# A change to a kernel

A Trainium2 kernel in raw Bass. Each change is traced through the code before it is run; then its result is given, and at the end why.

## The inputs

From the reference program:

~~~python
kernel_name = 'mk_seq_preln_d1_jaxref_r4_762ed8'
~~~

The reference program's inputs, by name, type and shape:

~~~text
L0_attn_x: float32 [8, 512, 256]
L0_attn_fWin: float32 [256, 1160]
L0_attn_fconvw: float32 [4, 1, 640]
L0_attn_fconvb: float32 [640]
L0_attn_fdtb: float32 [8]
L0_attn_fAlog: float32 [8]
L0_attn_fD: float32 [8]
L0_attn_fnormw: float32 [512]
L0_attn_fWout: float32 [512, 256]
L0_attn_bWin: float32 [256, 1160]
L0_attn_bconvw: float32 [4, 1, 640]
L0_attn_bconvb: float32 [640]
L0_attn_bdtb: float32 [8]
L0_attn_bAlog: float32 [8]
L0_attn_bD: float32 [8]
L0_attn_bnormw: float32 [512]
L0_attn_bWout: float32 [512, 256]
L0_attn_Wo: float32 [512, 256]
L0_attn_bo: float32 [256]
L0_ffn_W: float32 [256, 256]
L0_ffn_b: float32 [256]
L0_ffn_V_r: float32 [256, 32]
L0_ffn_C: float32 [256, 32]
~~~

## The kernel

This version passes the check below. Parts that the changes do not touch are left out, as marked.

~~~python
from contextlib import ExitStack
import concourse.bass as bass
from concourse import mybir
F32 = mybir.dt.float32
F32R = mybir.dt.float32r
ALU = mybir.AluOpType
ACT = mybir.ActivationFunctionType
P = 128
NB, T, D = 8, 512, 256
DI, NS, NH, HP = 512, 64, 8, 64
KW = 4
DPROJ = 2 * DI + 2 * NS + NH
Q = 128
NC = T // Q
KD = D // P
KI = DI // P
RANK = 32
EPS = 1e-5
A_FLOOR = -88.0
PIECES = 3
# ... lines 21 to 32 stand in the diff
LAST = ["1bt", "1x0", "1x1", "1x2", "1x3", "1s0", "1s1", "0ss", "0o0", "0o1", "1s2", "1o0", "1o1"]
assert len(LOOP) % 2 == 0
def misc_use(phase, it, name):
    if phase == "start":
        n = START.index(name)
# ... lines 38 to 43 left out
def build(nc, x, consts, selcol, win, convw, convb, dtb, alog, dskip, normw, woutT, wo, bo, ffT, ffb, vrT, cT, out):
    with ExitStack() as ctx:
        def sb(name, shape, dt=F32):
            return ctx.enter_context(nc.sbuf_tensor(name, shape, dt))
        def sem(name):
            return ctx.enter_context(nc.semaphore(name))
        cst = sb("cst", [P, 4, P])
# ... lines 51 to 53 left out
        w_hi = sb("w_hi", [P, 2, KD, DPROJ - NH], F32R)
        w_lo = sb("w_lo", [P, 2, KD, DPROJ - NH], F32R)
# ... lines 56 to 61 left out
        dsk = sb("dsk", [P, 2, KI])
        nw = sb("nw", [P, 2, KI])
        wc = sb("wc", [P, 2, KI, D])
        wff = sb("wff", [P, KD, D])
        bo_sb = sb("bo_sb", [P, D])
        ffb_sb = sb("ffb_sb", [P, D])
        xin = sb("xin", [P, NC, D])
        xres = sb("xres", [P, NC, D])
# ... lines 70 to 91 left out
        ot = sb("ot", [P, NC, D])
# ... lines 93 to 109 left out
        bs = sb("bs", [P, NH, T])
# ... lines 111 to 113 left out
        yg = sb("yg", [P, 2, KI, T])
        sq = sb("sq", [P, 2, T])
        sqsum = sb("sqsum", [P, T])
        flat = "p a t -> p (a t)"
        NW = DPROJ - NH
# ... lines 119 to 129 stand in the diff
        pj, py, mi = banks("pj", 3), banks("py", 2), banks("mi", 2)
        gm, = banks("gm", 1)
        tail_t, tail_f = [pj[1], pj[2], py[1], gm], [py[0], pj[0], mi[0], mi[1]]
        def ring(name, n=2):
            return [sem(f"{name}_full{i}") for i in range(n)], [sem(f"{name}_free{i}") for i in range(n)]
        pj_full, pj_free = ring("pj", 3)
        py_full, py_free = ring("py")
        mi_full, mi_free = ring("mi")
        (passed, i_loaded, c_loaded, v_loaded, f_loaded, setup_done, wdt_hi_ready, wdt_lo_ready, a_exp, x_loaded,
# ... lines 139 to 142 left out
         otb_ready, out_stored) = (sem(n) for n in (
            "passed i_loaded c_loaded v_loaded f_loaded setup_done wdt_hi_ready wdt_lo_ready a_exp x_loaded "
            "ln1_stats ln1_mv ln1_ve ln1_rstd xn_ready xnt_hi_ready xres_ready na_ready e_ready u_ready ln_ready "
            "r_ready al_ready s_ready wd_ready w_ready conv_first bc_ready "
# ... lines 147 to 152 stand in the diff
        end_ready = sem("end_ready")
        rows_stored, decays_ready, decays_stored = sem("rows_stored"), sem("decays_ready"), sem("decays_stored")
        bs_loaded = [sem(f"bs_loaded{p}") for p in range(KI)]
        es_loaded = [sem(f"es_loaded{p}") for p in range(KI)]
        rows_dram = nc.dram_tensor("rows_dram", (2, 2, NH, T), F32, kind="Internal").ap()
        sq_added = sem("sq_added")
        decayed, bounded = sem("decayed"), sem("bounded")
        gm_full, gm_ready = sem("gm_full"), sem("gm_ready")
        conv_step = [None, sem("conv_step1"), sem("conv_step2")]
        end_mixed, end_sums, end_ms, end_rms, end_res, end_stats, end_mv, end_var, end_rstd, end_shift = (sem(n) for n in (
            "end_mixed end_sums end_ms end_rms end_res end_stats end_mv end_var end_rstd end_shift").split())
# ... lines 164 to 174 stand in the diff
            return n % 3, b * (2 * NT // 3) + n // 3
        def py_use(b, d, p):
            n = KI * d + p
            return n % 2, b * KI + n // 2
        def alone(eng):
            eng.sem_inc(passed, 1)
# ... lines 181 to 218 stand in the diff
                    sp.dma_start(dst, bcm[NS:P, d, :]).then_inc(cc_loaded[d], 16)
            def put_rows(phase, it, b, d):
                bank, used = misc_use(phase, it, f"{d}ST")
                sp.wait_ge(mi_free[bank], used + 2)
                alone(sp)
                for c in range(NC):
                    sp.dma_start(rows_dram[d, 0, :, Q * c:Q * c + Q], s_rows[NH * c:NH * c + NH, d, 0, :]).then_inc(rows_stored, 16)
            def put_decays(b, d):
                sp.wait_ge(decays_ready, 2 * b + d + 1)
                alone(sp)
                for c in range(NC):
                    sp.dma_start(rows_dram[d, 1, :, Q * c:Q * c + Q], s_rows[NH * c:NH * c + NH, d, 1, :]).then_inc(decays_stored, 16)
            def pair_done(b, d, p):
                if not (isinstance(b, int) and b == d == 0):
                    bank, used = py_use(b - 1 + d, 1 - d, p)
# ... lines 234 to 239 stand in the diff
                pair_done(b, d, p)
                sp.dma_start(bs[:, 2 * p:2 * p + 2, :], rows_dram[d, 0, 2 * p:2 * p + 2, :].partition_broadcast(P)).then_inc(bs_loaded[p], 16)
            def repeat_decays(b, d, p):
# ... lines 243 to 246 left out
                for e2 in range(2):
                    sp.dma_start(es[HP * e2:HP * e2 + HP, p, LATER[d]],
                                 rows_dram[d, 1, 2 * p + e2, LATER[d]].partition_broadcast(HP)).then_inc(es_loaded[p], 16)
            def store(phase, it, b, c):
                bank, used = misc_use(phase, it, f"f{c}")
                sp.wait_ge(mi_free[bank], used + 2)
                alone(sp)
                sp.dma_start(out[b, Q * c:Q * c + Q, :], ot[:, c, :]).then_inc(out_stored, 16)
            def load_x(phase, it, b):
                bank, used = misc_use(phase, it, "a1")
                sp.wait_ge(mi_full[bank], used + 1)
                alone(sp)
                sp.dma_start(xin[:], x[b].rearrange("(c p) d -> p c d", p=P)).then_inc(x_loaded, 16)
            def load_residual(b):
                sp.wait_ge(xn2_ready, NC * b)
# ... lines 262 to 293 stand in the diff
                put_rows("loop", it, it + 1, 0)
                copy_c(it + 1, 0)
                repeat_heads(it + 1, 0, 0)
                put_decays(it + 1, 0)
                repeat_heads(it + 1, 0, 1)
# ... lines 299 to 312 left out
                copy_c(it + 1, 1)
                repeat_heads(it + 1, 1, 1)
                repeat_decays(it + 1, 1, 0)
                repeat_decays(it + 1, 1, 1)
                repeat_heads(it + 1, 1, 2)
# ... lines 318 to 323 stand in the diff
            for c in range(NC):
                sp.wait_ge(end_out, c + 1)
                sp.dma_start(out[NB - 1, Q * c:Q * c + Q, :], ot[:, c, :]).then_inc(out_stored, 16)
            sp.wait_ge(out_stored, 16 * NC * NB + 1)
        @block.tensor
        def _(pe):
            def misc(phase, it, name):
                bank, used = misc_use(phase, it, name)
                pe.wait_ge(mi_free[bank], used + 1)
                return mi[bank], mi_full[bank]
            def fold(n):
                if n == 0:
                    pe.wait_ge(g_loaded, 16 * 6)
# ... lines 337 to 346 left out
            def norm_transposed(phase, it, b):
# ... lines 348 to 353 left out
            def released(phase, it, name):
                bank, used = misc_use(phase, it, name)
                pe.wait_ge(mi_free[bank], used + 2)
            def wait_xnt(phase, it):
                for k in range(KD):
                    released(phase, it, f"a{k}")
                alone(pe)
            def three_passes(ps, hi, lo):
                for k in range(KD):
                    pe.matmul(ps[:], hi(k), xnt_hi[:, k, :], start=(k == 0), stop=False)
                    pe.matmul(ps[:], hi(k), xnt_lo[:, k, :], start=False, stop=False)
                    mm = pe.matmul(ps[:], lo(k), xnt_hi[:, k, :], start=False, stop=(k == KD - 1))
# ... lines 366 to 378 stand in the diff
                    mm = pe.matmul(ps[:], wdt_both[:, k, :], xnt_lo[:, k, :], start=False, stop=(k == KD - 1))
                mm.then_inc(full, 1)
            def dt_transposed(phase, it):
                released(phase, it, "dtm")
# ... lines 383 to 388 left out
            def sums(phase, it, b, d):
# ... lines 390 to 394 left out
            def s_transposed(phase, it, b, d):
                released(phase, it, f"{d}S")
                ps, full = misc(phase, it, f"{d}ST")
                alone(pe)
                pe.transpose(ps[0:NCH, 0:Q], s_all[:, d, 0].rearrange("p c h -> p (c h)"), ident).then_inc(full, 1)
# ... lines 400 to 518 left out
            def reversed_scan(phase, it, b, nxt):
# ... lines 520 to 565 left out
                if more:
                    project(nxt, 0, 6)
                if not more:
                    last_sums(b, 0)
                if more:
# ... lines 571 to 595 stand in the diff
                state(phase, it, b, 0, 1)
                state(phase, it, b, 0, 2)
# ... lines 598 to 610 stand in the diff
                sums(phase, it, b, 1)
                intra(b, 0, 1)
                project(b, 1, 3)
                s_transposed(phase, it, b, 1)
# ... lines 615 to 627 stand in the diff
                    feed(phase, it, 0)
                    feed(phase, it, 1)
# ... lines 630 to 634 left out
                    feed(phase, it, 3)
                inter(phase, it, b, 0, 3)
# ... lines 637 to 659 stand in the diff
                forward_scan("loop", it, it + 1, it)
# ... lines 661 to 683 left out
        def _(act):
            def misc(phase, it, name):
# ... lines 686 to 695 stand in the diff
                nc.scalar.activation(wdt_both[:], wdt, ACT.Copy).then_inc(wdt_hi_ready, 1)
                act.wait_ge(v_loaded, 16 * 8)
                nc.scalar.activation(arow[:], arow[:], ACT.Exp).then_inc(a_exp, 1)
            def fold(n):
                d, t = divmod(n, KI)
                if n == 0:
                    act.wait_ge(f_loaded, 16 * 8)
                ps, free = misc("start", 0, f"w{n}")
                nc.scalar.activation(wc[:, d, t, :], ps[:, 0:D], ACT.Copy, scale=nw[:, d, t:t + 1]).then_inc(free, 1)
            def norm_high(phase, it, k):
                ps, _ = misc(phase, it, f"a{k}")
                nc.scalar.activation(xnt_hi[:, k, :], ps[:], ACT.Copy).then_inc(xnt_hi_ready, 1)
            def dt_bias(phase, it):
                if phase == "loop":
                    act.wait_ge(out_stored, 16 * NC * it + 1)
                ps, free = misc(phase, it, "dtm")
                nc.scalar.activation(dt_t, ps[0:4 * NH, :], ACT.Identity, bias=dtb_sb[:, 0:1]).then_inc(free, 1)
            def soft_exp(b):
                act.wait_ge(na_ready, b + 1)
                nc.scalar.activation(e[:], na[:], ACT.Exp).then_inc(e_ready, 1)
            def soft_log(b):
                act.wait_ge(u_ready, b + 1)
                nc.scalar.activation(lnu[:], u1[:], ACT.Ln).then_inc(ln_ready, 1)
            def row_copy(phase, it, d):
                ps, free = misc(phase, it, f"{d}ST")
                nc.scalar.activation(s_rows[:, d, 0, :], ps[0:NCH, 0:Q], ACT.Copy).then_inc(free, 1)
            def row_decays(phase, it, d):
                bank, used = misc_use(phase, it, f"{d}ST")
                act.wait_ge(mi_free[bank], used + 2)
                nc.scalar.activation(s_rows[:, d, 1, :], s_rows[:, d, 0, :], ACT.Exp).then_inc(decays_ready, 1)
            def conv_start(b, d, t):
# ... lines 727 to 733 left out
            def conv_end(b, d, t):
# ... lines 735 to 740 left out
            def gate(b, d, t):
                bank, used = pj_use(b, d, t)
                act.wait_ge(pj_full[bank], used + 1)
                nc.scalar.activation(sz[:, d, t - NCONV, :], pj[bank][:], ACT.Silu).then_inc(pj_free[bank], 1)
# ... lines 745 to 759 left out
            def decay(b, d, h):
                act.wait_ge(bounded, NH * (2 * b + d) + h + 1)
                nc.scalar.activation(bs[:, h, :], bs[:, h, :], ACT.Exp, scale=-1.0).then_inc(decayed, 1)
            def square(phase, it, b, d, t):
                u = 2 * b + d
                act.wait_ge(yg_ready, KI * u + t + 1)
                if t == 0 and phase == "loop":
                    bank, used = misc_use(phase, it, f"{1 - d}ss")
                    act.wait_ge(mi_full[bank], used + 1)
# ... lines 769 to 773 left out
                nc.scalar.activation(to, yg[:, d, t, :], ACT.Square).then_inc(sq_step, 1)
# ... lines 775 to 778 left out
            def norm1_scale(b, c):
                act.wait_ge(ln1_shift, b + 1)
                nc.scalar.activation(xin[:, c, :], xin[:, c, :], ACT.Identity, bias=shift1[:, c:c + 1],
                                     scale=rstd1[:, c:c + 1]).then_inc(xn_ready, 1)
# ... lines 783 to 789 left out
            def last_square(b, t):
                act.wait_ge(yg_ready, KI * (2 * b + 1) + t + 1)
                nc.scalar.activation(last_squares[:, t, :], yg[:, 1, t, :], ACT.Square).then_inc(last_sq, 1)
# ... lines 793 to 796 left out
            def last_copy(c):
# ... lines 798 to 800 left out
                nc.scalar.activation(xn2t[:, c % 2], tail_t[c][:, 0:D].rearrange("p (k n) -> p k n", k=KD),
                                     ACT.Copy).then_inc(end_copied, 1)
            def conv_ends(b, d, *tiles):
                for t in tiles:
                    conv_end(b, d, t)
            def gates(b, d, *tiles):
                for t in tiles:
                    gate(b, d, t)
            def reversed_scan(phase, it, b, nxt):
# ... lines 810 to 858 left out
                if more:
# ... lines 860 to 867 left out
                    gate(nxt, 0, 7)
# ... lines 869 to 871 left out
                    square(phase, it, b, 1, 3)
# ... lines 873 to 898 stand in the diff
                bound(b, 0, 3)
# ... lines 900 to 912 stand in the diff
                conv_start(b, 1, 3)
                row_copy(phase, it, 1)
# ... lines 915 to 921 left out
                row_decays(phase, it, 1)
# ... lines 923 to 931 stand in the diff
                    norm1_scale(b + 1, 0)
                    norm1_scale(b + 1, 1)
                conv_start(b, 1, 4)
                conv_end(b, 1, 1)
# ... lines 936 to 939 left out
                conv_end(b, 1, 2)
                conv_end(b, 1, 3)
                gate(b, 1, 5)
                gate(b, 1, 6)
# ... lines 944 to 968 stand in the diff
                forward_scan("loop", it, it + 1)
# ... lines 970 to 978 left out
        def _(dve):
            for s in (*pj_free, *py_free, *mi_free):
                dve.sem_inc(s, 1)
            for s in (m_ready, c2_ready):
                dve.sem_inc(s, 2)
            dve.sem_inc(out_stored, 1)
            def misc(phase, it, name):
                bank, used = misc_use(phase, it, name)
                dve.wait_ge(mi_full[bank], used + 1)
                return mi[bank], mi_free[bank]
            def setup():
                dve.memset(wdt[:, :, 2 * NH:P], 0.0)
                dve.memset(dtb_sb[:], 0.0)
                dve.memset(halves[:], -0.5).then_inc(setup_done, 1)
# ... lines 993 to 1003 stand in the diff
                                  ALU.subtract).then_inc(wdt_lo_ready, 1)
                dve.wait_ge(a_exp, 1)
                dve.tensor_scalar(abc[:], arow[:].unsqueeze(1).broadcast_to([P, NC, 2 * NH]), -1.0, None,
                                  ALU.mult)
# ... lines 1008 to 1015 stand in the diff
                alone(dve)
                dve.bn_aggr(mv1[:, c, :], st1[:, c, :]).then_inc(ln1_mv, 1)
            def norm_low(phase, it, b, k):
                ps, free = misc(phase, it, f"a{k}")
                dve.wait_ge(xnt_hi_ready, KD * b + k + 1)
                dve.tensor_tensor(xnt_lo[:, k, :], ps[:], xnt_hi[:, k, :].bitcast(F32), ALU.subtract).then_inc(free, 1)
            def soft_in(phase, it):
                ps, free = misc(phase, it, "dtt")
                parts = ps[:, 0:4 * NCH].rearrange("p (c l n) -> p c n l", c=NC, l=2)
                dve.tensor_reduce(v[:], parts, mybir.AxisListType.X, ALU.add).then_inc(free, 1)
            def soft_abs(phase, it):
                bank, used = misc_use(phase, it, "dtt")
                dve.wait_ge(mi_free[bank], used + 2)
                dve.scalar_tensor_tensor(na[:], v[:], -1.0, v[:], ALU.mult, ALU.min).then_inc(na_ready, 1)
            def soft_one(b):
                dve.wait_ge(e_ready, b + 1)
                dve.tensor_scalar(u1[:], e[:], 1.0, None, ALU.add).then_inc(u_ready, 1)
            def soft_du(b):
                dve.wait_ge(u_ready, b + 1)
                dve.tensor_scalar(du[:], u1[:], -1.0, None, ALU.add).then_inc(du_ready, 1)
            def soft_dd(b):
                dve.wait_ge(du_ready, b + 1)
                dve.scalar_tensor_tensor(dd[:], du[:], 0.0, du[:], ALU.is_equal, ALU.add).then_inc(dd_ready, 1)
            def soft_rq(b):
                dve.wait_ge(dd_ready, b + 1)
                dve.reciprocal(rq[:], dd[:]).then_inc(rq_ready, 1)
            def soft_ratio(b):
                dve.wait_ge(ln_ready, b + 1)
                dve.wait_ge(rq_ready, b + 1)
                dve.tensor_tensor(r1[:], lnu[:], rq[:], ALU.mult).then_inc(r1_ready, 1)
            def soft_fill(b):
                dve.wait_ge(r1_ready, b + 1)
                dve.scalar_tensor_tensor(r2[:], du[:], 0.0, r1[:], ALU.is_equal, ALU.add).then_inc(r2_ready, 1)
            def soft_log1p(b):
                dve.wait_ge(r2_ready, b + 1)
                dve.tensor_tensor(r3[:], r2[:], e[:], ALU.mult).then_inc(r_ready, 1)
            def dt_value(b, d):
                cols = slice(NH * d, NH * d + NH)
                dve.wait_ge(r_ready, b + 1)
                dve.scalar_tensor_tensor(dt[:, d], v[:, :, cols], 0.0, r3[:, :, cols], ALU.max, ALU.add).then_inc(dt_ready[d], 1)
            def dt_decay(b, d):
                cols = slice(NH * d, NH * d + NH)
                dve.wait_ge(dt_ready[d], b + 1)
                dve.tensor_tensor(adt[:, d], dt[:, d], abc[:, :, cols], ALU.mult).then_inc(adt_ready[d], 1)
            def dt_floor(b, d):
                dve.wait_ge(adt_ready[d], b + 1)
                dve.tensor_scalar(al[:, d], adt[:, d], A_FLOOR, None, ALU.max).then_inc(al_ready, 1)
            def s_copy(phase, it, d):
                ps, free = misc(phase, it, f"{d}S")
                dve.tensor_copy(s_all[:, d].rearrange("p s c h -> p (s c h)"), ps[:, 0:2 * NCH]).then_inc(free, 1)
            def s_copied(phase, it, d):
                bank, used = misc_use(phase, it, f"{d}S")
                dve.wait_ge(mi_free[bank], used + 2)
            def s_neg(phase, it, d):
                s_copied(phase, it, d)
                dve.tensor_scalar(neg_s[:, d], s_all[:, d, 0].rearrange("p c h -> p (c h)"), -1.0, None,
                                  ALU.mult).then_inc(s_ready, 1)
            def s_rest(phase, it, d):
                s_copied(phase, it, d)
                s, end = (s_all[:, d, i].rearrange("p c h -> p (c h)") for i in range(2))
                dve.tensor_tensor(wd[:, d], end, s, ALU.subtract).then_inc(wd_ready, 1)
            def conv(b, d, t, s):
# ... lines 1078 to 1081 left out
                if s == 1:
                    dve.wait_ge(conv_first, NCONV * u + t + 1)
                else:
                    dve.wait_ge(conv_step[s - 1], NCONV * u + t + 1)
# ... lines 1086 to 1088 left out
            def convs(b, d, t):
                for s in range(1, KW):
                    conv(b, d, t, s)
            def x_tokens(phase, it, d, j):
                ps, free = misc(phase, it, f"{d}x{j}")
                c = ORDER[d][j]
                dve.tensor_tensor(xdt[:, c, :].rearrange("p (h q) -> p h q", h=NH), ps[:].rearrange("p (h q) -> p h q", h=NH),
                                  dt[:, d, c, :].unsqueeze(2).broadcast_to([P, NH, HP]), ALU.mult).then_inc(free, 1)
# ... lines 1097 to 1125 left out
            def gate(b, d, p):
                bank, used = py_use(b, d, p)
                dve.wait_ge(py_free[bank], used + 2)
                dve.tensor_tensor(yg[:, d, p, :], yg[:, d, p, :], sz[:, d, p, :], ALU.mult).then_inc(yg_ready, 1)
# ... lines 1130 to 1187 left out
            def reversed_scan(phase, it, b, nxt):
# ... lines 1189 to 1260 left out
                if more:
                    conv(nxt, 0, 4, 3)
                outputs(b, 1, 3)
                if not more:
                    gate(b, 1, 3)
            def forward_scan(phase, it, b, last):
# ... lines 1267 to 1274 stand in the diff
                dt_decay(b, 1)
                if ahead:
                    norm1_bn(b + 1, 0)
# ... lines 1278 to 1336 left out
                conv(b, 1, 2, 2)
                weights(phase, it, b, 0, 7)
                conv(b, 1, 3, 1)
                conv(b, 1, 3, 2)
# ... lines 1341 to 1349 stand in the diff
                if more:
                    feed(phase, it, last, 2)
                conv(b, 1, 4, 1)
                if more:
                    feed(phase, it, last, 3)
                conv(b, 1, 4, 2)
                conv(b, 1, 4, 3)
# ... lines 1357 to 1392 stand in the diff
                reversed_scan("loop", it, it, it + 1)
# ... lines 1394 to 1409 left out
        def _(pool):
            def keep_x(b):
                pool.wait_ge(r_loaded, 16 * (b + 1))
                pool.tensor_tensor(xres[:], xres[:], bo_sb[:].unsqueeze(1).broadcast_to([P, NC, D]), ALU.add).then_inc(xres_ready, 1)
# ... lines 1414 to 1443 left out
            def mean_square(phase, it, d):
                bank, used = misc_use(phase, it, f"{d}ss")
                pool.wait_ge(mi_free[bank], used + 2)
# ... lines 1447 to 1449 left out
            def decayed_x(phase, it, b, d, j):
# ... lines 1451 to 1453 left out
                pool.wait_ge(mi_free[bank], used + 2)
# ... lines 1455 to 1457 left out
                pool.tensor_tensor(xw[:, j, :].rearrange(hq, h=NH), xdt[:, c, :].rearrange(hq, h=NH),
                                   w_end[:, d, o:o + NH].unsqueeze(2).broadcast_to([P, NH, HP]), ALU.mult).then_inc(xw_ready, 1)
# ... lines 1460 to 1462 left out
            def decayed_state(phase, it, b, d, j):
# ... lines 1464 to 1466 left out
                pool.wait_ge(mi_free[bank], used + 2)
                o = ORDER[d][j] * NH
                pool.tensor_tensor(hs[:].rearrange("p r (e q) -> p (r e) q", e=2),
                                   hst[:, j - 1].rearrange("p r (e q) -> p (r e) q", e=2),
                                   e_end[:, d, o:o + NH].unsqueeze(2).broadcast_to([P, NH, HP]), ALU.mult).then_inc(hs_ready, 1)
            def gate(b, d, p):
                bank, used = py_use(b, d, p)
                pool.wait_ge(py_free[bank], used + 2)
                pool.tensor_tensor(yg[:, d, p, :], yg[:, d, p, :], sz[:, d, p, :], ALU.mult).then_inc(yg_ready, 1)
# ... lines 1476 to 1579 left out
def _arrays(inputs):
# ... lines 1581 to 1584 left out
    consts = np.zeros((P, 4, P), np.float32)
# ... lines 1586 to 1621 left out
~~~

## The check

Each version is built for the chip and then run in the instruction-level simulator with its race detector on. The run must end, and the outputs must be finite and agree with the reference within bounds. A version can fail by a data race, a semaphore race, a deadlock, NaN or inf, wrong values, a read of memory that it has not written, or a refusal by the build. The simulator fills memory that was never written with NaN and refuses most reads of bytes that still belong to an earlier tile.

## Change 1, to the kernel above

~~~diff
--- before.py
+++ after.py
@@ -21,12 +21,12 @@
 COLS = [2 * DI] + [DI + P * t for t in range(KI)] + [P * t for t in range(KI)]
 NCONV = 1 + KI
 NT = len(COLS)
+WIN = [slice(DI, 2 * DI + 2 * NS), slice(0, DI)]
 ORDER = [list(range(NC)), list(reversed(range(NC)))]
 LATER = [slice(Q, T), slice(0, T - Q)]
 FFN = ["t0", "t1", "f0", "f1", "t2", "t3", "f2", "f3"]
-START = (["a0", "a1", "dtm", "dtt", "0S", "0ST"]
-         + ["w0", "w1", "0bt", "0x0", "w2", "0x1", "0x2", "0x3", "w3", "0s0", "w4", "0s1", "0s2", "w5", "w6",
-     "1S", "1ST", "w7", "w8"])
+START = (["a0", "a1", "dtm", "dtt", "w0", "w1", "0S", "0ST", "w2", "w3", "w4", "w5", "w6", "w7", "w8"]
+         + ["0bt", "0x0", "0x1", "0x2", "0x3", "0s0", "0s1", "0s2", "1S", "1ST"])
 LOOP = ["1bt", "1x0", "1x1", "1x2", "1x3", "a0", "a1", "1s0", "1s1", "dtm", "dtt", "0ss", "0o0", "0o1",
         "1s2", "0S", "0ST", "0bt", "0x0", "0x1", "0x2", "0x3", "0s0", "1ss", "0s1", "0s2", "1o0", "1o1",
         "1S", "1ST", "t0", "t1", "f0", "f1", "t2", "t3", "f2", "f3"]
@@ -119,11 +119,11 @@
         raw_w = [[yg[:, 0].rearrange(flat)[:, 0:NW], yg[:, 1].rearrange(flat)[:, 0:NW]],
                  [xs[:, 1].rearrange(flat)[:, 0:NW], sz[:, 1].rearrange(flat)[:, 0:NW]]]
         wdt = hs[:, 0:KD, :]
-        raw_woutT = yg[:, 1]
-        raw_wo = xres[:]
-        raw_ffT = ot[:, 2:4, :]
+        raw_woutT = bs[:, 0:KI, :]
+        raw_wo = bs[:, KI:KI + 2, :].rearrange("p a (b n) -> p (a b) n", b=2)
+        raw_ffT = bs[:, KI + 2, :].rearrange("p (k n) -> p k n", k=KD)
         LOW = slice(HP, HP + RANK)
-        raw_vrT, raw_cT = ot[LOW, 0, :], ot[LOW, 1, :]
+        raw_vrT, raw_cT = bs[LOW, KI + 3, 0:D], bs[LOW, KI + 3, D:2 * D]
         last_squares = xs[:, 0]
         def banks(name, n):
             return [ctx.enter_context(nc.psum_tensor(f"{name}{i}", [P, T], F32)) for i in range(n)]
@@ -147,6 +147,7 @@
             "xs_ready xw_ready m_ready c2_ready hs_ready yg_ready sq_step sqsum_ready ms_ready rms_ready "
             "ln2_stats ln2_mv ln2_ve ln2_rstd xn2_ready otb_ready out_stored").split())
         last_sq = sem("last_sq")
+        wff_ready = sem("wff_ready")
         du_ready, dd_ready, rq_ready, r1_ready, r2_ready = (sem(n) for n in "du_ready dd_ready rq_ready r1_ready r2_ready".split())
         dt_ready, adt_ready = [sem("dt_ready_f"), sem("dt_ready_b")], [sem("adt_ready_f"), sem("adt_ready_b")]
         res_step = sem("res_step")
@@ -164,11 +165,12 @@
         end_turned, end_copied, end_fed, end_bias, end_out, end_added = (sem(n) for n in (
             "end_turned end_copied end_fed end_bias end_out end_added").split())
         g_loaded = sem("g_loaded")
+        x_first = [sem(f"x_first{c}") for c in range(NC)]
         r_loaded = sem("r_loaded")
         ln1_shift, ln2_shift = sem("ln1_shift"), sem("ln2_shift")
-        w_loaded = [sem("w_loaded_f"), sem("w_loaded_b")]
-        w_hi_ready = [sem("w_hi_ready_f"), sem("w_hi_ready_b")]
-        w_lo_ready = [sem("w_lo_ready_f"), sem("w_lo_ready_b")]
+        w_loaded = [[sem(f"w_loaded_{s}{g}") for g in range(2)] for s in "fb"]
+        w_hi_ready = [[sem(f"w_hi_ready_{s}{g}") for g in range(2)] for s in "fb"]
+        w_lo_ready = [[sem(f"w_lo_ready_{s}{g}") for g in range(2)] for s in "fb"]
         cc_loaded = [sem("cc_loaded_f"), sem("cc_loaded_b")]
         def pj_use(b, d, t):
             n = NT * d + t
@@ -181,38 +183,44 @@
         block = ctx.enter_context(nc.Block())
         @block.sync
         def _(sp):
-            def load_win(d):
-                for k in range(KD):
-                    sp.dma_start(raw_w[d][k], win[d][P * k:P * k + P, 0:NW]).then_inc(w_loaded[d], 16)
-            sp.dma_start(xin[:], x[0].rearrange("(c p) d -> p c d", p=P)).then_inc(x_loaded, 16)
-            sp.dma_start(cst[:], consts).then_inc(i_loaded, 16)
-            load_win(0)
-            for d in range(2):
-                sp.dma_start(wdt[:, :, NH * d:NH * d + NH],
-                             win[d][:, NW:DPROJ].rearrange("(k p) n -> p k n", p=P)).then_inc(c_loaded, 16)
-            for d in range(2):
+            def load_first(c):
+                sp.dma_start(xin[:, c, :], x[0, Q * c:Q * c + Q, :]).then_inc(x_first[c], 16)
+            def load_consts():
+                sp.dma_start(cst[:], consts).then_inc(i_loaded, 16)
+            def load_win(d, g, k):
+                sp.dma_start(raw_w[d][k][:, WIN[g]], win[d][P * k:P * k + P, WIN[g]]).then_inc(w_loaded[d][g], 16)
+            def load_dt():
+                sp.wait_ge(setup_done, 1)
+                for d in range(2):
+                    sp.dma_start(wdt[:, :, NH * d:NH * d + NH],
+                                 win[d][:, NW:DPROJ].rearrange("(k p) n -> p k n", p=P)).then_inc(c_loaded, 16)
+            def load_small(d):
+                if d == 0:
+                    sp.wait_ge(setup_done, 1)
                 sp.dma_start(cw[:, d], convw[d]).then_inc(v_loaded, 16)
                 sp.dma_start(cb[:, d], convb[d]).then_inc(v_loaded, 16)
-                if d == 0:
-                    sp.wait_ge(setup_done, 1)
                 sp.dma_start(dtb_sb[NH * d:NH * d + NH, :], dtb[d].rearrange("(h o) -> h o", o=1)).then_inc(v_loaded, 16)
                 sp.dma_start(arow[:, NH * d:NH * d + NH], alog[d].partition_broadcast(P)).then_inc(v_loaded, 16)
-            load_win(1)
-            for d in range(2):
-                sp.dma_start(nw[:, d], normw[d]).then_inc(f_loaded, 16)
-                for e2 in range(2):
-                    sp.dma_start(dsk[HP * e2:HP * e2 + HP, d, :],
-                                 dskip[d][e2].partition_broadcast(HP)).then_inc(f_loaded, 16)
-            sp.dma_start(bo_sb[:], bo.partition_broadcast(P)).then_inc(f_loaded, 16)
-            sp.dma_start(ffb_sb[:], ffb.partition_broadcast(P)).then_inc(f_loaded, 16)
-            sp.dma_start(raw_wo, wo.rearrange("(m p) n -> p m n", p=P)).then_inc(g_loaded, 16)
-            sp.dma_start(raw_ffT, ffT.rearrange("(k p) n -> p k n", p=P)).then_inc(g_loaded, 16)
-            sp.dma_start(raw_vrT, vrT).then_inc(g_loaded, 16)
-            sp.dma_start(raw_cT, cT).then_inc(g_loaded, 16)
-            sp.wait_ge(w_lo_ready[0], KD)
-            for d in range(2):
-                sp.dma_start(raw_woutT[:, 2 * d:2 * d + 2, :],
-                             woutT[d].rearrange("(m p) n -> p m n", p=P)).then_inc(g_loaded, 16)
+            def load_rest():
+                for d in range(2):
+                    sp.dma_start(nw[:, d], normw[d]).then_inc(f_loaded, 16)
+                    for e2 in range(2):
+                        sp.dma_start(dsk[HP * e2:HP * e2 + HP, d, :],
+                                     dskip[d][e2].partition_broadcast(HP)).then_inc(f_loaded, 16)
+                sp.dma_start(bo_sb[:], bo.partition_broadcast(P)).then_inc(f_loaded, 16)
+                sp.dma_start(ffb_sb[:], ffb.partition_broadcast(P)).then_inc(f_loaded, 16)
+            def load_fold(d):
+                if d == 0:
+                    sp.dma_start(raw_wo, wo.rearrange("(m p) n -> p m n", p=P)).then_inc(g_loaded, 16)
+                if d < 2:
+                    sp.dma_start(raw_woutT[:, 2 * d:2 * d + 2, :],
+                                 woutT[d].rearrange("(m p) n -> p m n", p=P)).then_inc(g_loaded, 16)
+                else:
+                    sp.dma_start(raw_ffT, ffT.rearrange("(k p) n -> p k n", p=P)).then_inc(g_loaded, 16)
+                    sp.dma_start(raw_vrT, vrT).then_inc(g_loaded, 16)
+                    sp.dma_start(raw_cT, cT).then_inc(g_loaded, 16)
+            def load_residual0():
+                sp.dma_start(xres[:], x[0].rearrange("(c p) d -> p c d", p=P)).then_inc(r_loaded, 16)
             def copy_c(b, d):
                 sp.wait_ge(bc_ready, 2 * b + d + 1)
                 for dst in (cc[0:NS, d, :], cc[NS:P, d, :], cz[0:NS, :]):
@@ -234,6 +242,11 @@
                     sp.wait_ge(py_full[bank], used + 1)
                     alone(sp)
             def repeat_heads(b, d, p):
+                if isinstance(b, int) and b == d == p == 0:
+                    for n in range(2 * KI + 1):
+                        bank, used = misc_use("start", 0, f"w{n}")
+                        sp.wait_ge(mi_full[bank], used + 1)
+                    sp.wait_ge(wff_ready, 1)
                 if p == 0:
                     sp.wait_ge(rows_stored, 16 * NC * (2 * b + d + 1))
                     alone(sp)
@@ -262,32 +275,51 @@
                 sp.wait_ge(otb_ready, b)
                 alone(sp)
                 sp.dma_start(xres[:], x[b].rearrange("(c p) d -> p c d", p=P)).then_inc(r_loaded, 16)
-            load_x("start", 0, 1)
-            copy_c(0, 0)
-            put_rows("start", 0, 0, 0)
-            repeat_heads(0, 0, 0)
-            put_decays(0, 0)
-            repeat_decays(0, 0, 0)
-            repeat_heads(0, 0, 1)
-            repeat_decays(0, 0, 1)
-            repeat_heads(0, 0, 2)
-            repeat_decays(0, 0, 2)
-            repeat_heads(0, 0, 3)
-            repeat_decays(0, 0, 3)
-            bank, used = misc_use("start", 0, f"w{2 * KI - 1}")
-            sp.wait_ge(mi_full[bank], used + 1)
-            sp.dma_start(xres[:], x[0].rearrange("(c p) d -> p c d", p=P)).then_inc(r_loaded, 16)
-            copy_c(0, 1)
-            put_rows("start", 0, 0, 1)
-            repeat_heads(0, 1, 0)
-            put_decays(0, 1)
-            repeat_decays(0, 1, 0)
-            repeat_heads(0, 1, 1)
-            repeat_decays(0, 1, 1)
-            repeat_heads(0, 1, 2)
-            repeat_decays(0, 1, 2)
-            repeat_heads(0, 1, 3)
-            repeat_decays(0, 1, 3)
+            def opening():
+                load_first(0)
+                load_first(1)
+                load_first(2)
+                load_first(3)
+                load_consts()
+                load_win(0, 0, 0)
+                load_win(0, 0, 1)
+                load_dt()
+                load_small(0)
+                load_small(1)
+                load_win(0, 1, 0)
+                load_win(0, 1, 1)
+                load_rest()
+                load_fold(0)
+                load_fold(1)
+                load_fold(2)
+                load_win(1, 0, 0)
+                load_win(1, 0, 1)
+                load_win(1, 1, 0)
+                load_win(1, 1, 1)
+                load_residual0()
+                load_x("start", 0, 1)
+                copy_c(0, 0)
+                put_rows("start", 0, 0, 0)
+                repeat_heads(0, 0, 0)
+                put_decays(0, 0)
+                repeat_decays(0, 0, 0)
+                repeat_heads(0, 0, 1)
+                repeat_decays(0, 0, 1)
+                repeat_heads(0, 0, 2)
+                repeat_decays(0, 0, 2)
+                repeat_heads(0, 0, 3)
+                repeat_decays(0, 0, 3)
+                copy_c(0, 1)
+                put_rows("start", 0, 0, 1)
+                repeat_heads(0, 1, 0)
+                put_decays(0, 1)
+                repeat_decays(0, 1, 0)
+                repeat_heads(0, 1, 1)
+                repeat_decays(0, 1, 1)
+                repeat_heads(0, 1, 2)
+                repeat_decays(0, 1, 2)
+                repeat_heads(0, 1, 3)
+                repeat_decays(0, 1, 3)
             def turn(it, more):
                 if more:
                     load_x("loop", it, it + 2)
@@ -318,6 +350,7 @@
                 repeat_heads(it + 1, 1, 3)
                 repeat_decays(it + 1, 1, 2)
                 repeat_decays(it + 1, 1, 3)
+            opening()
             with sp.Fori(0, NB - 2) as it:
                 turn(it, True)
             turn(NB - 2, False)
@@ -366,13 +399,15 @@
                 return mm
             def project(b, d, t):
                 bank, used = pj_use(b, d, t)
-                if isinstance(b, int) and b == t == 0 and d == 1:
-                    pe.wait_ge(w_lo_ready[1], KD)
+                if isinstance(b, int) and b == 0 and t in (0, NCONV):
+                    pe.wait_ge(w_lo_ready[d][t // NCONV], KD)
                 pe.wait_ge(pj_free[bank], used + 1)
                 c0 = COLS[t]
                 three_passes(pj[bank], lambda k: w_hi[:, d, k, c0:c0 + P],
                              lambda k: w_lo[:, d, k, c0:c0 + P]).then_inc(pj_full[bank], 1)
             def dt_project(phase, it):
+                if phase == "start":
+                    pe.wait_ge(wdt_lo_ready, 1)
                 ps, full = misc(phase, it, "dtm")
                 for k in range(KD):
                     pe.matmul(ps[:], wdt_both[:, k, :], xnt_hi[:, k, :], start=(k == 0), stop=False)
@@ -571,25 +606,16 @@
                     project(nxt, 0, 7)
             def forward_scan(phase, it, b, last):
                 more = phase == "loop"
-                if not more:
-                    fold(0)
-                    fold(1)
                 project(b, 0, NT - 1)
                 b_tokens(phase, it, b, 0)
                 x_tokens(phase, it, b, 0, 0)
-                if not more:
-                    fold(2)
                 scores(phase, it, b, 0)
                 x_tokens(phase, it, b, 0, 1)
                 x_tokens(phase, it, b, 0, 2)
                 project(b, 1, 0)
                 x_tokens(phase, it, b, 0, 3)
-                if not more:
-                    fold(3)
                 state(phase, it, b, 0, 0)
                 project(b, 1, 1)
-                if not more:
-                    fold(4)
                 project(b, 1, 2)
                 if more:
                     squares(phase, it, last, 1)
@@ -598,13 +624,8 @@
                 intra(b, 0, 0)
                 if more:
                     mix(phase, it, last, 1, 0)
-                if not more:
-                    fold(5)
-                if more:
                     mix(phase, it, last, 1, 1)
                     mix(phase, it, last, 1, 2)
-                if not more:
-                    fold(6)
                 inter(phase, it, b, 0, 0)
                 if more:
                     mix(phase, it, last, 1, 3)
@@ -615,13 +636,8 @@
                 inter(phase, it, b, 0, 1)
                 project(b, 1, 4)
                 intra(b, 0, 2)
-                if not more:
-                    fold(7)
                 if more:
                     norm2_transposed(phase, it, last, 0)
-                if not more:
-                    fold(8)
-                if more:
                     norm2_transposed(phase, it, last, 1)
                 inter(phase, it, b, 0, 2)
                 if more:
@@ -637,23 +653,32 @@
                 project(b, 1, 5)
                 project(b, 1, 6)
                 project(b, 1, 7)
+            def opening():
+                norm_transposed("start", 0, 0)
+                wait_xnt("start", 0)
+                project(0, 0, 0)
+                dt_project("start", 0)
+                project(0, 0, 1)
+                dt_transposed("start", 0)
+                project(0, 0, 2)
+                project(0, 0, 3)
+                project(0, 0, 4)
+                project(0, 0, 5)
+                fold(0)
+                fold(1)
+                sums("start", 0, 0, 0)
+                s_transposed("start", 0, 0, 0)
+                fold(2)
+                project(0, 0, 6)
+                fold(3)
+                project(0, 0, 7)
+                fold(4)
+                fold(5)
+                fold(6)
+                fold(7)
+                fold(8)
             pe.wait_ge(i_loaded, 16)
-            norm_transposed("start", 0, 0)
-            wait_xnt("start", 0)
-            pe.wait_ge(w_lo_ready[0], KD)
-            project(0, 0, 0)
-            pe.wait_ge(wdt_lo_ready, 1)
-            dt_project("start", 0)
-            project(0, 0, 1)
-            dt_transposed("start", 0)
-            project(0, 0, 2)
-            project(0, 0, 3)
-            project(0, 0, 4)
-            project(0, 0, 5)
-            sums("start", 0, 0, 0)
-            project(0, 0, 6)
-            s_transposed("start", 0, 0, 0)
-            project(0, 0, 7)
+            opening()
             forward_scan("start", 0, 0, None)
             with pe.Fori(0, NB - 2) as it:
                 reversed_scan("loop", it, it, it + 1)
@@ -686,10 +711,9 @@
                 bank, used = misc_use(phase, it, name)
                 act.wait_ge(mi_full[bank], used + 1)
                 return mi[bank], mi_free[bank]
-            def split_high(d):
-                act.wait_ge(w_loaded[d], 16 * KD)
-                for k in range(KD):
-                    nc.scalar.activation(w_hi[:, d, k, :], raw_w[d][k], ACT.Copy).then_inc(w_hi_ready[d], 1)
+            def split_high(d, g, k):
+                act.wait_ge(w_loaded[d][g], 16 * KD)
+                nc.scalar.activation(w_hi[:, d, k, WIN[g]], raw_w[d][k][:, WIN[g]], ACT.Copy).then_inc(w_hi_ready[d][g], 1)
             def split_dt_high():
                 act.wait_ge(c_loaded, 16 * 2)
                 act.wait_ge(setup_done, 1)
@@ -873,26 +897,16 @@
             def forward_scan(phase, it, b):
                 more = phase == "loop"
                 ahead = not (isinstance(b, int) and b == NB - 1)
-                if not more:
-                    fold(0)
-                    split_high(1)
-                    fold(1)
                 b_tokens(phase, it, 0)
-                if not more:
-                    fold(2)
                 gate(b, 0, NT - 1)
                 decay_w(b, 0)
                 bound(b, 0, 0)
                 bound(b, 0, 1)
-                if not more:
-                    fold(3)
                 decay(b, 0, 0)
                 decay_e(b, 0)
                 conv_start(b, 1, 0)
                 decay(b, 0, 1)
                 conv_start(b, 1, 1)
-                if not more:
-                    fold(4)
                 bound(b, 0, 2)
                 decay(b, 0, 2)
                 conv_start(b, 1, 2)
@@ -900,13 +914,9 @@
                 decay(b, 0, 3)
                 bound(b, 0, 4)
                 bound(b, 0, 5)
-                if not more:
-                    fold(5)
                 decay(b, 0, 4)
                 decay(b, 0, 5)
                 bound(b, 0, 6)
-                if not more:
-                    fold(6)
                 decay(b, 0, 6)
                 bound(b, 0, 7)
                 square(phase, it, b, 0, 0)
@@ -923,9 +933,6 @@
                 conv_end(b, 1, 0)
                 if more:
                     norm2_scale(b - 1, 3)
-                if not more:
-                    fold(7)
-                if more:
                     norm2(phase, it, 2)
                     norm2(phase, it, 3)
                 if ahead:
@@ -944,25 +951,49 @@
                 conv_end(b, 1, 4)
                 gate(b, 1, 7)
                 square(phase, it, b, 0, 2)
-            for c in range(NC):
-                norm1_scale(0, c)
-            split_high(0)
-            for k in range(KD):
-                norm_high("start", 0, k)
-            split_dt_high()
-            conv_start(0, 0, 0)
-            dt_bias("start", 0)
-            conv_start(0, 0, 1)
-            soft_exp(0)
-            conv_start(0, 0, 2)
-            soft_log(0)
-            conv_start(0, 0, 3)
-            conv_start(0, 0, 4)
-            row_copy("start", 0, 0)
-            row_decays("start", 0, 0)
-            conv_ends(0, 0, 0, 1, 2)
-            conv_ends(0, 0, 3, 4)
-            gates(0, 0, 5, 6, 7)
+            def opening():
+                split_high(0, 0, 0)
+                split_high(0, 0, 1)
+                norm1_scale(0, 0)
+                norm1_scale(0, 1)
+                norm1_scale(0, 2)
+                norm1_scale(0, 3)
+                norm_high("start", 0, 0)
+                norm_high("start", 0, 1)
+                split_dt_high()
+                split_high(0, 1, 0)
+                split_high(0, 1, 1)
+                conv_start(0, 0, 0)
+                dt_bias("start", 0)
+                conv_start(0, 0, 1)
+                soft_exp(0)
+                conv_start(0, 0, 2)
+                soft_log(0)
+                conv_start(0, 0, 3)
+                conv_start(0, 0, 4)
+                split_high(1, 0, 0)
+                split_high(1, 0, 1)
+                split_high(1, 1, 0)
+                split_high(1, 1, 1)
+                fold(0)
+                fold(1)
+                row_copy("start", 0, 0)
+                row_decays("start", 0, 0)
+                fold(2)
+                fold(3)
+                conv_end(0, 0, 0)
+                conv_end(0, 0, 1)
+                conv_end(0, 0, 2)
+                conv_end(0, 0, 3)
+                conv_end(0, 0, 4)
+                gate(0, 0, 5)
+                gate(0, 0, 6)
+                gate(0, 0, 7)
+                fold(4)
+                fold(5)
+                fold(6)
+                fold(7)
+            opening()
             forward_scan("start", 0, 0)
             with act.Fori(0, NB - 2) as it:
                 reversed_scan("loop", it, it, it + 1)
@@ -993,11 +1024,10 @@
             def zeros():
                 dve.memset(cz[NS:P, :], 0.0)
                 dve.memset(hst[:], 0.0).then_inc(setup_done, 1)
-            def split_low(d):
-                for k in range(KD):
-                    dve.wait_ge(w_hi_ready[d], k + 1)
-                    dve.tensor_tensor(w_lo[:, d, k, :], raw_w[d][k], w_hi[:, d, k, :].bitcast(F32),
-                                      ALU.subtract).then_inc(w_lo_ready[d], 1)
+            def split_low(d, g, k):
+                dve.wait_ge(w_hi_ready[d][g], k + 1)
+                dve.tensor_tensor(w_lo[:, d, k, WIN[g]], raw_w[d][k][:, WIN[g]], w_hi[:, d, k, WIN[g]].bitcast(F32),
+                                  ALU.subtract).then_inc(w_lo_ready[d][g], 1)
             def split_dt_low():
                 dve.wait_ge(wdt_hi_ready, 1)
                 dve.tensor_tensor(wdt_both[:, :, 2 * NH:4 * NH], wdt[:, :, 0:2 * NH], wdt_both[:, :, 0:2 * NH].bitcast(F32),
@@ -1008,8 +1038,12 @@
             def fold_ffn():
                 ps, free = misc("start", 0, f"w{2 * KI}")
                 dve.tensor_tensor(wff[:], ps[:].rearrange("p (k n) -> p k n", k=KD), raw_ffT, ALU.add).then_inc(free, 1)
+                dve.sem_inc(wff_ready, 1)
             def norm1_bn(b, c):
-                dve.wait_ge(x_loaded, 16 * (b + 1))
+                if isinstance(b, int) and b == 0:
+                    dve.wait_ge(x_first[c], 16)
+                else:
+                    dve.wait_ge(x_loaded, 16 * b)
                 dve.bn_stats(st1[:, c, :], xin[:, c, :]).then_inc(ln1_stats, 1)
             def norm1_aggr(b, c):
                 dve.wait_ge(ln1_stats, NC * b + c + 1)
@@ -1267,8 +1301,6 @@
                 more = phase == "loop"
                 ahead = not (isinstance(b, int) and b == NB - 1)
                 dt_value(b, 1)
-                if not more:
-                    split_low(1)
                 x_tokens(phase, it, 0, 0)
                 scores(b, 0)
                 x_tokens(phase, it, 0, 1)
@@ -1341,9 +1373,6 @@
                 conv(b, 1, 2, 3)
                 if more:
                     feed(phase, it, last, 0)
-                if not more:
-                    fold_ffn()
-                if more:
                     feed(phase, it, last, 1)
                 outputs(b, 0, 2)
                 conv(b, 1, 3, 3)
@@ -1357,36 +1386,60 @@
                 s_neg(phase, it, 1)
                 s_rest(phase, it, 1)
                 outputs(b, 0, 3)
+            def opening():
+                zeros()
+                norm1_bn(0, 0)
+                norm1_bn(0, 1)
+                norm1_bn(0, 2)
+                norm1_bn(0, 3)
+                norm1_aggr(0, 0)
+                norm1_aggr(0, 1)
+                norm1_aggr(0, 2)
+                norm1_aggr(0, 3)
+                split_low(0, 0, 0)
+                split_low(0, 0, 1)
+                norm_low("start", 0, 0, 0)
+                norm_low("start", 0, 0, 1)
+                split_dt_low()
+                split_low(0, 1, 0)
+                split_low(0, 1, 1)
+                conv(0, 0, 0, 1)
+                conv(0, 0, 0, 2)
+                conv(0, 0, 0, 3)
+                conv(0, 0, 1, 1)
+                conv(0, 0, 1, 2)
+                conv(0, 0, 1, 3)
+                soft_in("start", 0)
+                soft_abs("start", 0)
+                soft_one(0)
+                soft_du(0)
+                soft_dd(0)
+                soft_rq(0)
+                conv(0, 0, 2, 1)
+                conv(0, 0, 2, 2)
+                conv(0, 0, 2, 3)
+                soft_ratio(0)
+                soft_fill(0)
+                soft_log1p(0)
+                dt_value(0, 0)
+                dt_decay(0, 0)
+                dt_floor(0, 0)
+                conv(0, 0, 3, 1)
+                conv(0, 0, 3, 2)
+                conv(0, 0, 3, 3)
+                s_copy("start", 0, 0)
+                s_neg("start", 0, 0)
+                s_rest("start", 0, 0)
+                conv(0, 0, 4, 1)
+                conv(0, 0, 4, 2)
+                conv(0, 0, 4, 3)
+                split_low(1, 0, 0)
+                split_low(1, 0, 1)
+                split_low(1, 1, 0)
+                split_low(1, 1, 1)
+                fold_ffn()
             setup()
-            zeros()
-            for c in range(NC):
-                norm1_bn(0, c)
-            for c in range(NC):
-                norm1_aggr(0, c)
-            split_low(0)
-            for k in range(KD):
-                norm_low("start", 0, 0, k)
-            split_dt_low()
-            convs(0, 0, 0)
-            convs(0, 0, 1)
-            soft_in("start", 0)
-            soft_abs("start", 0)
-            soft_one(0)
-            soft_du(0)
-            soft_dd(0)
-            soft_rq(0)
-            convs(0, 0, 2)
-            soft_ratio(0)
-            soft_fill(0)
-            soft_log1p(0)
-            dt_value(0, 0)
-            dt_decay(0, 0)
-            dt_floor(0, 0)
-            convs(0, 0, 3)
-            convs(0, 0, 4)
-            s_copy("start", 0, 0)
-            s_neg("start", 0, 0)
-            s_rest("start", 0, 0)
+            opening()
             dve.wait_ge(f_loaded, 16 * 8)
             forward_scan("start", 0, 0, None)
             with dve.Fori(0, NB - 2) as it:
~~~

### Trace

1. Hunks in order.
- `WIN` splits columns into 512:1152 (g=0) and 0:512 (g=1); `START` moves w0..w8 ahead of `0bt`.
- `raw_woutT`, `raw_wo`, `raw_ffT`, `raw_vrT`, `raw_cT` move into `bs`.
- New semaphores `wff_ready`, `x_first[c]`; `w_loaded`, `w_hi_ready`, `w_lo_ready` become [d][g].
- SP: loads become helpers; `load_dt` waits `setup_done`; the `w_lo_ready[0]` wait goes.
- SP `repeat_heads(0,0,0)` waits on `mi_full` of w0..w8 and on `wff_ready`.
- SP `opening()` reorders loads; the `xres` load loses its w7 wait.
- PE `project` and `dt_project` carry the weight waits; folds move to `opening()`.
- ACT `split_high(d,g,k)`; folds move to `opening()`.
- DVE `split_low(d,g,k)`; `fold_ffn` gains `sem_inc(wff_ready, 1)`; `norm1_bn` waits change; new `opening()`.

2. Shapes. DPROJ = 1024+128+8 = 1160, NW = 1152. The two `WIN` slices cover 0:1152. COLS = [1024, 512, 640, 768, 896, 0, 128, 256, 384]; t=0..4 read inside 512:1152, t=5..8 inside 0:512. `t // NCONV` gives 0 at t=0 and 1 at t=5, the matching groups. In `bs` [P,8,512]: `raw_woutT` is rows 0:4, the shape of the old `yg[:, 1]`; `raw_wo` rows 4:6 gives [P,4,256], as `xres`; `raw_ffT` row 6 gives [P,2,256]; `raw_vrT` and `raw_cT` take halves of row 7 on partitions 64:96. The five regions are disjoint and in bounds.

3. START parity. The new list has 15+10 = 25 names, the old 6+19 = 25. With banks alternating by index: a0 0, a1 1, dtm 0, dtt 1, w0 0, w1 1, 0S 0, 0ST 1, w2 0, w3 1, w4 0, w5 1, w6 0, w7 1, w8 0, 0bt 1. The rest of `misc_use` is left out; the total is unchanged, so LOOP offsets stay. PE issues a0, a1, dtm, dtt, w0, w1, 0S, 0ST, w2..w8, then 0bt, the list order.

4. Counts. `w_loaded[d][g]` gets two DMAs, 32, and `split_high` waits `16 * KD` = 32, the full total. `w_hi_ready[d][g]` gets two ACT increments in k order; DVE waits k+1. `w_lo_ready[d][g]` reaches 2 = KD. `v_loaded` 8 DMAs, `f_loaded` 2×3+2 = 8, `g_loaded` 2+1+3 = 6 against `16 * 6`, `c_loaded` 2. `x_loaded` now starts with x[1]; `norm1_bn(1, c)` waits `16 * b` = 16, b=7 waits 112 after seven loads. Any other `x_loaded` waiter would sit in left-out lines. `setup_done >= 1` now orders the `wdt` DMA behind the memset of columns 16:128, which are disjoint from its 0:16 anyway.

5. Can the opening deadlock? All SP loads up to `load_residual0` wait only on `setup_done`, raised by DVE's first instructions. The old coupling of `woutT` to `w_lo_ready[0]` is gone.
- PE `project(0,0,5)`: n=5, bank 2, used 1, needs `pj_free[2] >= 2`, freed by the consumer of t=2 (`conv_start(0,0,2)` or the DVE convs of t=2, lines left out); both come before anything that needs a fold. `w_lo_ready[0][1]` comes early in DVE's list.
- `fold(0)` needs bank 0 freed by ACT `dt_bias`; `fold(1)` needs bank 1 freed by DVE `soft_in`. Both precede.
- `sums` needs w0 freed by ACT `fold(0)`, which follows `conv_start(0,0,4)` and four `split_high(1,..)`; these need PE project 4 and DMAs only.
- `s_transposed` needs DVE `s_copy` and ACT `fold(1)`. `fold(2)` needs `s_copy`; `fold(3)` needs `row_copy`, which ACT runs after `fold(1)`.
- `project(0,0,6)`: bank 0, used 2, needs t=3 freed; DVE conv(0,0,3,*) precedes `s_copy`. `project(0,0,7)` needs t=4 freed; DVE conv(0,0,4,*) follows `s_rest` and needs only `conv_start(0,0,4)`.
- ACT `gate(0,0,7)` needs project 7, which follows PE `fold(3)`, met above. ACT folds 4..7 then follow PE folds 4..7 in step; PE `fold(8)` needs w6 freed; DVE `fold_ffn` frees w8 for 0x0.
The chain has no cycle.

6. SP at `repeat_heads(0,0,0)` waits for w8 full. Do the folds need anything SP issues later? They need `g_loaded` and `f_loaded`, issued earlier. The nine waits each name a value that PE's ordered increments reach. These order every PE read of `bs` rows 0:6 and 7 before the overwrite.

7. Aliases of `raw_w`. `raw_w[0]` lies in `yg[:,0]` and `yg[:,1]`, no longer shared with `raw_woutT`. `raw_w[1]` lies in `xs[:,1]` and `sz[:,1]`; ACT's `split_high(1,..)` and DVE's `split_low(1,..)` now finish earlier. Writes of direction 1 follow `project(0,1,0)`, which waits `w_lo_ready[1][0]`; that covers columns 512:1152 only. Columns 0:512 are read by `split_low(1,1,*)`, whose completion precedes `fold_ffn` on DVE, and PE's `0x0` waits for the `free` of `fold_ffn` (bank 0) before `project(b,1,0)`. The read is ordered through that wait. `xres` is no longer `raw_wo`, so the dropped w7 wait guarded nothing that remains.

8. Is DVE's read of `raw_ffT` ordered before the next write of `bs` row 6? The lines:
`dve.tensor_tensor(wff[:], ps[:]..., raw_ffT, ALU.add).then_inc(free, 1)`
`dve.sem_inc(wff_ready, 1)`
The first is an engine instruction and its completion raises `mi_free[0]`. The second is a separate semaphore instruction. The Trainium skill, "PSUM — Partial Sum Buffer", states that semaphore operations run on the sequencer, which waits only for earlier instructions to be dispatched, so such an increment can fire while the engine instruction is in flight. `wff_ready >= 1` therefore tells SP only that DVE passed its wait on `mi_full` for w8 and issued the add.

9. Writers of `bs[:, 6, :]` after that. `repeat_heads(0,0,3)` issues `sp.dma_start(bs[:, 6:8, :], rows_dram[...])`. SP's waits between `wff_ready` and that DMA:
- `rows_stored >= 64`, its own DMAs from `put_rows`;
- `pair_done(0,0,p)`, skipped because `b == d == 0`;
- `decays_ready >= 1` from ACT `row_decays`, issued before ACT `fold(2)` and long before w8;
- the waits of `repeat_decays`, left out; the printed DMA there reads `rows_dram[d, 1]`, written by `put_decays`.
`copy_c(0,0)` waited on `bc_ready`, whose producer is left out; it cannot follow `fold_ffn` by any printed line, since `conv_end(0,0,0)` precedes ACT folds 4..7. No printed wait reads `mi_free[0]` at the w8 count. The DMA write to row 6 and the DVE read of `raw_ffT` have no completion edge between them: a write-after-read on SBUF.

10. Is `wff_ready` itself ambiguous? One increment, one wait for 1, no clear. The wait can be met by one increment only, so the fault lies in the data ordering and not in the count.

11. Weighing. Shapes, counts and the opening order close without refusal or deadlock. The one open fault is step 9: the unordered pair exists on every schedule, although the several DMAs in between make actual corruption unlikely, so values would probably stay right. The race detector is expected to report the DMA into `bs[:, 6:8, :]` against DVE's read of `raw_ffT`. The forecast is a data race; a pass would need a left-out wait in `repeat_decays`, or a detector that orders `sem_inc` behind the add.

Verdict before the run: it fails with a data race (chance of passing: 27 in 100).

### Result

The version failed with a data race.

~~~text
RaceCondition: Single-core race (core 0)
WRITE(bs) without proper synchronization with prior op READ(bs) which is DVE instruction #56, but this WRITE is only synchronized with DVE instructions through #51. The current op is SDMA packets on HWDGE queue of SP (qSPDynamicHW) engines 0,1,2,3,4,5,6,7,8,9,10,11,12,13,14,15 (#59 on engine 0).
Prior Instruction I-3126 : DVE TensorTensor wait:S[mi_full0]>=8 out=[dt.float32@wff_set:[[512, 128], [1, 512]]] in=[dt.float32@mi0_set:[[512, 128], [1, 512]], dt.float32@bs_set+3072:[[4096, 128], [1, 512]]] op=AluOpType.add  update:S[mi_free0]++1
Current Instruction I-134 :  SP DMACopy out=[dt.float32@bs_set+3072:[[4096, 128], [1, 1024]]] in=[dt.float32@rows_dram_set+3072:[[0, 128], [1, 1024]]] queue=qSPDynamicHW mode=Copy oob_is_err=True cce_op=AluOpType.bypass single_packet=False ant_dge_precooked=True  update:S[bs_loaded3]+=16
~~~

## Trying a fix

Steps 8 and 9 found this fault. DVE instruction #56 is `fold_ffn`'s add, reading `bs` row 6 (+3072); SP's wait on `wff_ready` covers DVE only through #51. A repair must make SP wait for the add's own increment, `mi_free0`, at w8's count.

~~~diff
--- before.py
+++ after.py
@@ -148,5 +148,4 @@
             "ln2_stats ln2_mv ln2_ve ln2_rstd xn2_ready otb_ready out_stored").split())
         last_sq = sem("last_sq")
-        wff_ready = sem("wff_ready")
         du_ready, dd_ready, rq_ready, r1_ready, r2_ready = (sem(n) for n in "du_ready dd_ready rq_ready r1_ready r2_ready".split())
         dt_ready, adt_ready = [sem("dt_ready_f"), sem("dt_ready_b")], [sem("adt_ready_f"), sem("adt_ready_b")]
@@ -247,5 +246,5 @@
                         bank, used = misc_use("start", 0, f"w{n}")
                         sp.wait_ge(mi_full[bank], used + 1)
-                    sp.wait_ge(wff_ready, 1)
+                    sp.wait_ge(mi_free[bank], used + 2)
                 if p == 0:
                     sp.wait_ge(rows_stored, 16 * NC * (2 * b + d + 1))
@@ -1039,5 +1038,4 @@
                 ps, free = misc("start", 0, f"w{2 * KI}")
                 dve.tensor_tensor(wff[:], ps[:].rearrange("p (k n) -> p k n", k=KD), raw_ffT, ALU.add).then_inc(free, 1)
-                dve.sem_inc(wff_ready, 1)
             def norm1_bn(b, c):
                 if isinstance(b, int) and b == 0:
~~~

After the loop `bank, used` are those of w8: bank 0, used 7, so SP waits for `mi_free0` at 9, the increment the add raises on completion. Every later use of bank 0 is ordered behind it through PE, so the count stays unambiguous. The add needs nothing that SP issues later, so no deadlock follows. The remaining risk is a hidden second race, such as `keep_x(0)` reading `bo_sb` after the earlier residual load. Chance of passing: 85 in 100.

The patched version passed the check.

The patched version passed, so the race is gone and the longer wait causes no deadlock in the simulator; it was not run on a chip. The pass reports none of the `keep_x(0)` race that the forecast feared. The patch cures the fault: SP now waits for the add itself. The opening order and the staging in `bs` stay. Rows 0:6 wait too, although the add does not read them; the wait could stand before `repeat_heads(0, 0, 3)`. The wait on `mi_free0` is one repair and not, as the text before the run says, the one that a repair must use: SP could also wait for an increment on a drain that DVE runs after the add.

## Why change 1 failed

The rule comes from the Trainium skill, "PSUM — Partial Sum Buffer": an increment on a sequencer instruction does not signal that earlier engine instructions have completed; one attached to the engine instruction, or placed on a drain, does. Before the change `raw_ffT` lay in `ot[:, 2:4, :]`, which the DMAs of `repeat_heads` do not write.

By that page the edge is missing on a chip too; whether the DMA, issued several waits later, lands during the read is not run.

The trace in hindsight. The forecast was right. Steps 8 and 9 decided it, and both hold. Steps 3, 4, 5 and 9 rested on left-out lines (`misc_use`, other `x_loaded` waiters, who frees `pj`, the waits of `repeat_decays`). The message bears out step 3's bank for w8 and settles the doubts of steps 9 and 11: no hidden wait orders the pair, and the detector does not order `sem_inc` behind the add. The patched version keeps the opening order and the `raw_w` aliases and passes, which supports steps 5 and 7 in the simulator only. Step 7 says too much in one place: that the dropped w7 wait "guarded nothing that remains". Through ACT's wait on `f_loaded` in `fold(0)`, it also put the residual load, and so the read of `bo_sb` in `keep_x(0)`, behind the load of `bo_sb`. The printed `keep_x` waits only for `r_loaded`; some of Pool's other waits are left out, and the pass reports no race there.

To carry over. When a staging buffer is moved into memory that a later DMA overwrites, check that the DMA's issuer waits, directly or through other waits, for the completion of every engine instruction that reads it: for example for an increment attached with `then_inc` to the reading instruction, or for one on a drain after it. A standalone `sem_inc` after that instruction, with no wait for its completion and no drain in between, does not signal its completion.
